# A change to a kernel

A Trainium2 kernel in Tile for eight cores. Each change is traced through the code before it is run; then its result is given, and at the end why.

## The inputs

From the reference program:

~~~python
kernel_name = 'mk_seq_preln_d1_jaxref_r4_21166e'
_drawn_inputs = setup_float32
def setup_float32(seed: int=0):
    np.random.seed(seed)
    _w = jnp.asarray
    def _L0_attn_setup():
        import jax, jax.numpy as jnp
        import numpy as np
        N_EMBED = 512
        N_HEAD = 16
        HEAD_DIM = N_EMBED // N_HEAD
        BATCH, SEQ = (2, 512)
        def _rotate_half(t):
            d = t.shape[-1] // 2
            x1, x2 = (t[..., :d], t[..., d:])
            return jnp.concatenate([-x2, x1], axis=-1)
        key = jax.random.key(0)
        k1, k2, k3 = jax.random.split(key, 3)
        x = jax.random.normal(k1, (BATCH, SEQ, N_EMBED), dtype=jnp.float32)
        w_attn = jax.random.normal(k2, (N_EMBED, (N_HEAD + 2) * HEAD_DIM), dtype=jnp.float32) * N_EMBED ** (-0.5)
        w_out = jax.random.normal(k3, (N_EMBED, N_EMBED), dtype=jnp.float32) * N_EMBED ** (-0.5)
        return {'x': x, 'w_attn': w_attn, 'w_out': w_out}
    _L0_attn_in = _L0_attn_setup()
    def _L0_ffn_setup():
        import jax, jax.numpy as jnp
        import numpy as np
        SEQ, BS, D, F, E = (256, 2, 512, 512, 8)
        key = jax.random.key(0)
        ks = jax.random.split(key, 8)
        s = 0.02
        return {'hidden_states': jax.random.normal(ks[0], (SEQ, BS, D), jnp.float32), 'router_w': jax.random.normal(ks[1], (D, E), jnp.float32) * s, 'gate_w': jax.random.normal(ks[2], (E, D, F), jnp.float32) * s, 'up_w': jax.random.normal(ks[3], (E, D, F), jnp.float32) * s, 'down_w': jax.random.normal(ks[4], (E, F, D), jnp.float32) * s, 'shared_gate_w': jax.random.normal(ks[5], (D, F), jnp.float32) * s, 'shared_up_w': jax.random.normal(ks[6], (D, F), jnp.float32) * s, 'shared_down_w': jax.random.normal(ks[7], (F, D), jnp.float32) * s}
    _L0_ffn_in = _L0_ffn_setup()
    _d = {'L0_attn_x': _L0_attn_in['x'], 'L0_attn_w_attn': _L0_attn_in['w_attn'], 'L0_attn_w_out': _L0_attn_in['w_out'], 'L0_ffn_router_w': _L0_ffn_in['router_w'], 'L0_ffn_gate_w': _L0_ffn_in['gate_w'], 'L0_ffn_up_w': _L0_ffn_in['up_w'], 'L0_ffn_down_w': _L0_ffn_in['down_w'], 'L0_ffn_shared_gate_w': _L0_ffn_in['shared_gate_w'], 'L0_ffn_shared_up_w': _L0_ffn_in['shared_up_w'], 'L0_ffn_shared_down_w': _L0_ffn_in['shared_down_w']}
    _x0 = _d['L0_attn_x']
    _d['L0_attn_x'] = jax.random.normal(jax.random.fold_in(jax.random.key(0), 1), (8, 512, 512), dtype=_x0.dtype)
    del _x0
    return _d
def setup_float32(seed=0):
    import zlib
    import numpy as np
    out = dict(_drawn_inputs(seed))
    spreads = {}
    factors = {'L0_ffn_router_w': 2.862,
     'L0_ffn_gate_w': 2.704,
     'L0_ffn_up_w': 2.676,
     'L0_ffn_down_w': 2.676}
    for name, (base, spread) in spreads.items():
        noise = np.random.default_rng([zlib.crc32(name.encode()), seed]).standard_normal(out[name].shape)
        drawn = base * np.exp(spread * noise) if base else spread * noise
        out[name] = jnp.asarray(drawn.astype(out[name].dtype))
    for name, factor in factors.items():
        out[name] = (out[name] * factor).astype(out[name].dtype)
    return out
def setup_inputs():
    return {k: jnp.asarray(v).astype(jnp.bfloat16) for k, v in setup_float32(0).items()}
~~~

## The kernel

This version passes the check below. Parts that the changes do not touch are left out, as marked.

~~~python
import contextlib
import ml_dtypes
import numpy as np
import concourse.bass as bass
import concourse.tile as tile
from concourse import mybir
from concourse.libnrt import PhysicalAddress, get_dma_mask_from_physical, logical_to_physical_core_id
BF = mybir.dt.bfloat16
F32 = mybir.dt.float32
I32 = mybir.dt.int32
I16 = mybir.dt.int16
ACT = mybir.ActivationFunctionType
ALU = mybir.AluOpType
AX = mybir.AxisListType
# ... lines 15 to 28 left out
def _consts():
# ... lines 30 to 36 left out
    ident = np.eye(128)
# ... lines 38 to 47 left out
    mats = np.concatenate([ident, tri, ones, sel.reshape(128, 160), msk, base], axis=1).astype(bf)
    w8 = np.tile(np.tile(8.0 - np.arange(8), 4)[None, :], (128, 1))
# ... lines 50 to 53 left out
    f32 = np.concatenate([ident, w8, part, ab, np.full((128, 4), EPS), np.full((128, 4), -0.5), base, np.ones((128, 8))], axis=1).astype(np.float32)
    slots = np.tile(np.arange(NSLOT)[None, :], (128, 1)).astype(np.int16)
    return trig, mats, f32, slots
class Banks:
    def __init__(self, banks, **names):
        self.banks, self.names, self.turn = banks, names, {}
    def tile(self, shape, dtype, name, bufs=None):
        i = self.turn[name] = self.turn.get(name, -1) + 1
        b = self.banks[self.names[name][i % len(self.names[name])]]
        if dtype != F32:
            b = b.bitcast(dtype)
        n = int(np.prod(shape[1:]))
        b = b[:, 0:n]
        if len(shape) == 3:
            b = b.rearrange("p (a n) -> p a n", a=shape[1])
        if len(shape) == 4:
            b = b.rearrange("p (a b n) -> p a b n", a=shape[1], b=shape[2])
        return b
def kernel(tc, ins, outs):
# ... lines 73 to 80 left out
    with tc.tile_pool(name="const", bufs=1) as cp, tc.tile_pool(name="wts", bufs=1) as wp, tc.tile_pool(name="keep", bufs=1) as kp, contextlib.ExitStack() as outer:
        hx = cp.tile([128, 8, 512], BF, name="hx")
        x_sb, hs = hx[:, 0:4, :], hx[:, 4:8, :]
# ... lines 84 to 86 left out
        wo = wp.tile([128, 4, 512], BF, name="wo")
# ... lines 88 to 90 left out
        ident, tri, ones = (mt[:, 128 * i : 128 * (i + 1)] for i in range(3))
# ... lines 92 to 95 left out
        w8 = fc32[:, 128:160].rearrange("p (t e) -> p t e", e=8)
# ... lines 97 to 101 left out
        x1 = cp.tile([128, 4, 512], F32, name="x1")
        n2 = cp.tile([128, 2, 4, 512], BF, name="n2")
        n2T = cp.tile([128, 2, 4, 512], BF, name="n2T")
        ob, xs = n2[:, 0, :, :], n2[:, 1, :, :]
        y = n2T[:, 0, :, :]
        qa = kp.tile([128, 9, 512], BF, name="qa")
        qk, attnT = qa[:, 0:5, :], qa[:, 5:9, :]
# ... lines 109 to 114 left out
        bad = kp.tile([1, 1], I32, name="bad")
        sc = kp.tile([128, 4], F32, name="sc")
        slot = kp.tile([128, 4], F32, name="slot")
        rk = kp.tile([128, 4, 8], F32, name="rk")
        first = kp.tile([128, 9], F32, name="first")
        nums = kp.tile([1, 16], I32, name="nums")
        dense = kp.tile([128, 2, 4], BF, name="dense")
        ohw = kp.tile([128, 4, 8], BF, name="ohw")
        oh = kp.tile([128, 4, 8], BF, name="oh")
# ... lines 124 to 134 stand in the diff
            rs = sp.tile([128, 1], F32, name="rs")
            nc.vector.bn_stats(out=st[:], in_=pw)
            nc.vector.bn_aggr(out=mv[:], in_=st[:])
            nc.vector.tensor_scalar(out=rs[:], in0=mv[:, 1:2], scalar1=EPS, scalar2=None, op0=ALU.add)
            nc.gpsimd.tensor_tensor(out=rs[:], in0=rs[:], in1=mhalf4[:, 0:1], op=ALU.pow)
            return mv, rs
        def ln2_shift(mv, rs, sp):
            nm = sp.tile([128, 1], F32, name="nm")
            nc.gpsimd.tensor_scalar(out=nm[:], in0=mv[:, 0:1], scalar1=rs[:], scalar2=-1.0, op0=ALU.mult, op1=ALU.mult)
            return nm
        def ln2_norm(src, mv, rs, n2f):
            nc.vector.tensor_scalar(out=n2f, in0=src, scalar1=mv[:, 0:1], scalar2=rs[:], op0=ALU.subtract, op1=ALU.mult)
            return n2f
        def ln2(tb, pw, sp):
            mv, rs = ln2_stats(pw, sp)
            nc.vector.tensor_copy(out=x1[:, tb, :], in_=pw)
            n2f = ln2_norm(x1[:, tb, :], mv, rs, G[:, 2, :].bitcast(F32))
            nc.gpsimd.tensor_copy(out=n2[:, 0, tb, :], in_=n2f)
            nc.gpsimd.tensor_tensor(out=n2[:, 1, tb, :], in0=n2f, in1=n2[:, 0, tb, :], op=ALU.subtract)
        def transp(tb, hl, pt, act):
            for dc in range(4):
                nc.tensor.transpose(pt[:, dc, :], n2[:, hl, tb, dc * 128 : (dc + 1) * 128], ident)
            if act:
                nc.scalar.copy(out=n2T[:, hl, :, tb * 128 : tb * 128 + 128], in_=pt[:])
            else:
                nc.vector.tensor_copy(out=n2T[:, hl, :, tb * 128 : tb * 128 + 128], in_=pt[:])
        def shared_gu_mm(qh, fc, p, parts=(0, 1)):
            hsl = slice(qh * 256, qh * 256 + 256)
            for i in parts:
                w = (wsg, wsu)[i]
                for dc in range(4):
                    nc.tensor.matmul(p[:, i, :], lhsT=w[:, dc, fc * 128 : (fc + 1) * 128], rhs=n2T[:, 0, dc, hsl], start=dc == 0, stop=dc == 3)
        def shared_gu_silu(p, sp, g=None):
            g = g if g is not None else sp.tile([128, 256], F32, name="g")
            nc.scalar.activation(out=g[:], in_=p[:, 0, :], func=ACT.Silu)
            return g
        def shared_gu_act(qh, fc, p, sp, g=None):
            g = g if g is not None else shared_gu_silu(p, sp)
            nc.vector.tensor_tensor(out=hs[:, fc, qh * 256 : qh * 256 + 256], in0=g[:], in1=p[:, 1, :], op=ALU.mult)
        def shared_down(tb, dsl, pd, fcs=range(4)):
            for fc in fcs:
                nc.tensor.matmul(pd, lhsT=hs[:, fc, tb * 128 : tb * 128 + 128], rhs=wsd[:, fc, dsl], start=fc == 0, stop=False)
# ... lines 177 to 197 stand in the diff
        def ranks(ppos, base):
            for tb in range(4):
                if base:
                    nc.tensor.matmul(ppos[:, tb, :], lhsT=ones, rhs=base128, start=True, stop=False)
                for t2 in range(tb):
                    nc.tensor.matmul(ppos[:, tb, :], lhsT=ones, rhs=oh[:, t2, :], start=t2 == 0 and not base, stop=False)
                nc.tensor.matmul(ppos[:, tb, :], lhsT=tri, rhs=oh[:, tb, :], start=tb == 0 and not base, stop=True)
        def slots_fast(ppos, sp):
            t1 = sp.tile([128, 4, 8], F32, name="rt1", bufs=1)
            nc.vector.tensor_tensor(out=t1[:], in0=ppos[:], in1=oh[:], op=ALU.mult)
            nc.vector.reduce_sum(out=slot[:], in_=t1[:], axis=AX.X)
        def slots_of(r, sp):
            t1 = sp.tile([128, 4, 8], F32, name="rt1", bufs=1)
            t2 = sp.tile([128, 4], F32, name="rt2", bufs=1)
            nc.vector.tensor_scalar(out=t1[:], in0=r[:], scalar1=0.0, scalar2=None, op0=ALU.is_ge)
            nc.vector.tensor_tensor(out=ohw[:], in0=t1[:], in1=oh[:], op=ALU.mult)
            nc.vector.tensor_scalar(out=t1[:], in0=r[:], scalar1=float(CAP), scalar2=None, op0=ALU.is_lt)
            nc.vector.tensor_tensor(out=ohw[:], in0=t1[:], in1=ohw[:], op=ALU.mult)
            nc.vector.tensor_tensor(out=t1[:], in0=base, in1=r[:], op=ALU.add)
            nc.vector.tensor_tensor(out=t1[:], in0=t1[:], in1=ohw[:], op=ALU.mult)
            nc.vector.reduce_sum(out=slot[:], in_=t1[:], axis=AX.X)
            nc.vector.reduce_sum(out=t2[:], in_=ohw[:], axis=AX.X)
            nc.vector.tensor_scalar(out=t2[:], in0=t2[:], scalar1=-BIG, scalar2=BIG, op0=ALU.mult, op1=ALU.add)
            nc.vector.tensor_tensor(out=slot[:], in0=slot[:], in1=t2[:], op=ALU.add)
        def firsts(pc):
            nc.vector.tensor_tensor_scan(out=first[:, 1:9], data0=ones8, data1=pc, initial=0.0, op0=ALU.mult, op1=ALU.add)
            nc.vector.tensor_scalar(out=nums[:, 8:16], in0=first[0:1, 0:8], scalar1=512.0, scalar2=None, op0=ALU.min)
        def dense_slots(oh, sp):
            t1 = sp.tile([128, 4, 8], F32, name="rt3", bufs=1)
            t2 = sp.tile([128, 8], F32, name="rt4", bufs=1)
            t3 = sp.tile([128, 4], F32, name="rt5", bufs=1)
            nc.vector.tensor_tensor(out=t2[:], in0=first[:, 0:8], in1=base[:, 0, :], op=ALU.subtract)
            nc.vector.tensor_tensor(out=t1[:], in0=t2[:].unsqueeze(1).broadcast_to([128, 4, 8]), in1=oh[:], op=ALU.mult)
            nc.vector.reduce_sum(out=t3[:], in_=t1[:], axis=AX.X)
# ... lines 232 to 241 stand in the diff
                for tb in range(4):
                    nc.vector.tensor_scalar(out=G[:, tb, hsl], in0=sl16[:, hsl], scalar1=slot[:, tb : tb + 1], scalar2=None, op0=ALU.is_equal)
        def shaped(ap, e, dyn):
            return ap.shape_from_register(nc.tensor.shape_register(e)) if dyn else ap
        def gather(bank, halves=(0, 1), dyn=False):
            for half in halves:
                for dc in range(4):
                    pg = bank(half * 4 + dc)
                    for e in range(half * 4, half * 4 + 4):
                        for tb in range(4):
                            nc.tensor.matmul(shaped(pg[:, e % 4 * CAP : e % 4 * CAP + CAP], e, dyn), lhsT=xs[:, tb, dc * 128 : (dc + 1) * 128], rhs=shaped(G[:, tb, e * CAP : e * CAP + CAP], e, dyn), start=tb == 0, stop=tb == 3)
                    nc.scalar.copy(out=xg[:, dc, half * 512 : half * 512 + 512], in_=pg)
        def slot_rows(prow):
            for tb in range(4):
                for i in range(2):
                    nc.tensor.matmul(prow[:, tb, :], lhsT=dense[:, i, tb : tb + 1].broadcast_to([128, 128]), rhs=ident, start=i == 0, stop=i == 1)
            nc.scalar.copy(out=slotrow, in_=prow.rearrange("p a b -> p (a b)"))
        def build_s():
            for k in range(4):
                nc.vector.tensor_scalar(out=S[:, k, :], in0=slotrow, scalar1=partid[:, k : k + 1], scalar2=None, op0=ALU.is_equal)
        def trouble(pc, sp):
            om = sp.tile([1, 1], F32, name="om", bufs=1)
            nc.vector.reduce_max(out=om[:], in_=pc[0:1, :], axis=AX.X)
            nc.vector.scalar_tensor_tensor(out=om[:], in0=om[:], scalar=float(CAP), in1=flag[:], op0=ALU.is_gt, op1=ALU.add)
            nc.vector.scalar_tensor_tensor(out=om[:], in0=first[0:1, 8:9], scalar=512.0, in1=om[:], op0=ALU.is_gt, op1=ALU.add)
            nc.vector.tensor_scalar(out=bad[:], in0=om[:], scalar1=0.5, scalar2=None, op0=ALU.is_gt)
        def load_nums(o, engine):
            return nc.values_load_multi_w_load_instructions(nums[0:1, o : o + 8], engines=[engine], min_val=0, max_val=512, skip_runtime_bounds_check_because="clamped when written")[1]
        def load_rest():
            nc.sync.dma_start(out=wo[:], in_=ins["L0_attn_w_out"][:, :].rearrange("(c p) n -> p c n", p=128))
# ... lines 272 to 280 left out
        with contextlib.ExitStack() as stack:
            sp = outer.enter_context(tc.tile_pool(name="fr", bufs=2))
            stack.enter_context(tc.manual_schedule())
            attn = stack.enter_context(contextlib.ExitStack())
            ap = attn.enter_context(tc.tile_pool(name="att", bufs=1))
            pp = outer.enter_context(tc.tile_pool(name="attp", bufs=1, space=PSUM))
            ring = stack.enter_context(contextlib.ExitStack())
            pr = ring.enter_context(tc.tile_pool(name="ringp", bufs=3, space=PSUM))
# ... lines 289 to 295 left out
            for tb in range(4):
                nc.sync.dma_start(out=x_sb[:, tb, :], in_=xv[:, tb, :])
# ... lines 298 to 308 left out
            for _ in range(7):
                pw = ps_tile()
                nc.tensor.matmul(pw[:, 0, :], lhsT=wu[:, 0:128], rhs=wu[:], start=True, stop=True)
# ... lines 312 to 356 left out
            pmm = pp.tile([128, 512], F32, name="pzo")
# ... lines 358 to 367 left out
                p = pp.tile([128, 512], F32, name="pm")
# ... lines 369 to 383 left out
            prs = pp.tile([128, 512], F32, name="pzo")
# ... lines 385 to 391 left out
            u1 = ap.tile([128, 512], F32, name="t1", bufs=2)
            u2 = ap.tile([128, 512], F32, name="t2", bufs=2)
            a0, b0 = u1[:, 0:256], u2[:, 0:256]
            nc.vector.tensor_tensor(out=t1[:], in0=pk[:, 0, :], in1=cosT, op=ALU.mult)
            nc.vector.tensor_tensor(out=t2[:, H[0]], in0=pk[:, 1, H[0]], in1=sinT[:, H[0]], op=ALU.mult)
            nc.vector.tensor_tensor(out=t1[:, H[0]], in0=t1[:, H[0]], in1=t2[:, H[0]], op=ALU.add)
            nc.vector.stream_shuffle(out=b0, in_=p0, mask=swap)
            nc.vector.tensor_tensor(out=a0, in0=p0, in1=cosT[:, H[0]], op=ALU.mult)
            nc.vector.tensor_tensor(out=b0, in0=b0, in1=sinT[:, H[0]], op=ALU.mult)
            nc.vector.tensor_tensor(out=a0, in0=a0, in1=b0, op=ALU.add)
            nc.vector.tensor_tensor(out=qk[:, 4, H[0]], in0=t1[:, H[0]], in1=rrow[:, H[0]], op=ALU.mult)
            nc.vector.tensor_tensor(out=qk[:, 0, H[0]], in0=a0, in1=rrow[:, H[0]], op=ALU.mult)
            nc.vector.tensor_tensor(out=t2[:, H[1]], in0=pk[:, 1, H[1]], in1=sinT[:, H[1]], op=ALU.mult)
            nc.vector.tensor_tensor(out=t1[:, H[1]], in0=t1[:, H[1]], in1=t2[:, H[1]], op=ALU.add)
            nc.vector.tensor_tensor(out=qk[:, 4, H[1]], in0=t1[:, H[1]], in1=rrow[:, H[1]], op=ALU.mult)
            def tables(h):
                for o, t in ((cosR, cosT), (sinR, sinT)):
                    nc.gpsimd.tensor_tensor(out=o[:, H[h]], in0=t[:, H[h]], in1=rrow[:, H[h]], op=ALU.mult)
            tables(0)
            pv = pp.tile([128, 4, 32], F32, name="pzo")
# ... lines 412 to 415 left out
            nc.vector.tensor_tensor(out=vt[:, :, 0:32], in0=pv[:], in1=rstd[:].unsqueeze(2).broadcast_to([128, 4, 32]), op=ALU.mult)
            pTs = {}
            def scores(u):
                qh, c, kp = u
                pT = pTs[u] = ap.tile([128, 4, 2, 256], BF, name="pT", bufs=4)
                pss = [ps_tile() for _ in range(2)]
                for kk in range(2):
                    kb = 2 * kp + kk
                    for h in range(4):
                        r = slice(h * 32, h * 32 + 32)
                        nc.tensor.matmul(pss[h // 2][:, h % 2, kk * 256 : kk * 256 + 256], lhsT=qk[r, 4, kb * 128 : (kb + 1) * 128], rhs=qk[r, c, qh * 256 : qh * 256 + 256], start=True, stop=True, tile_position=(h * 32, 0))
                for hp in range(2):
                    nc.scalar.activation(out=pT[:, 2 * hp : 2 * hp + 2, :, :].rearrange("p a b q -> p (a b q)"), in_=pss[hp][:].rearrange("p a q -> p (a q)"), func=ACT.Exp, scale=SCALE)
            def pv(qh, c):
                p = pp.tile([128, 512], F32, name="pzo")
# ... lines 431 to 436 left out
                rz = ap.tile([128, 2, 4], F32, name="rz", bufs=2)
                nc.vector.reciprocal(out=rz[:], in_=o[:, :, :, 32])
                an = ap.tile([128, 2, 128], BF, name="an", bufs=2)
                nc.vector.tensor_tensor(out=an[:].rearrange("p t (h d) -> p t h d", h=4), in0=o[:, :, :, 0:32], in1=rz[:].unsqueeze(3).broadcast_to([128, 2, 4, 32]), op=ALU.mult)
                held["an"] = p, an
            def pv_tr(qh, c, ts, act=False):
                p, an = held["an"]
                tt = p[:].bitcast(BF)[:, 640:896].rearrange("p (t n) -> p t n", t=2)
                for t in ts:
                    nc.tensor.transpose(tt[:, t, :], an[:, t, :], ident)
                o = qh * 256 + ts[0] * 128
                (nc.scalar.copy if act else nc.vector.tensor_copy)(out=attnT[:, c, o : o + 128 * len(ts)], in_=tt[:, ts[0] : ts[-1] + 1, :])
            fill, held = {}, {}
            def at(i, f):
                fill.setdefault(i, []).append(f)
            def rope(c, qh):
                rope_el(c, qh, rope_mm(c, qh))
            def check_sq(c):
                sq = held[c] = ap.tile([128, 512], BF, name=f"sq{c}")
                src = qk[:, c, :]
                nc.gpsimd.tensor_tensor(out=sq[:], in0=src, in1=src, op=ALU.mult)
            def check_max(pn):
                for c in range(5):
                    nc.tensor.matmul(pn[0:32, :], lhsT=sel[:, c, :], rhs=held[c][:], start=c == 0, stop=c == 4)
                mx = held["mx"] = sp.tile([32, 1], F32, name="mx", bufs=1)
                nc.vector.reduce_max(out=mx[:], in_=pn[0:32, :], axis=AX.X)
            def check_flag_mm(pf):
                nc.tensor.matmul(pf[0:1, 0:32], lhsT=held["mx"][:], rhs=ident32[0:32, 0:32], start=True, stop=True)
            def check_flag(pf):
                mr = sp.tile([1, 2], F32, name="mr", bufs=1)
                nc.vector.reduce_max(out=mr[:, 0:1], in_=pf[0:1, 0:16], axis=AX.X)
                nc.vector.tensor_tensor(out=mr[:, 1:2], in0=pf[0:1, 16:17], in1=mr[:, 0:1], op=ALU.mult)
# ... lines 469 to 477 stand in the diff
                nc.gpsimd.tensor_tensor(out=n2[:, 1, tb, :], in0=n2f, in1=n2[:, 0, tb, :], op=ALU.subtract)
            def post_tr(tb):
                p = pp.tile([128, 512], F32, name="pm")[:].bitcast(BF).rearrange("p (a c n) -> p a c n", a=2, c=4)
                for hl in range(2):
                    for dc in range(4):
                        nc.tensor.transpose(p[:, hl, dc, :], n2[:, hl, tb, dc * 128 : (dc + 1) * 128], ident)
                nc.vector.tensor_copy(out=n2T[:, :, :, tb * 128 : tb * 128 + 128], in_=p)
            def shared_gu(qh, fc):
                p = pp.tile([128, 2, 256], F32, name="pm")
                shared_gu_mm(qh, fc, p)
                shared_gu_act(qh, fc, p, sp)
            for i, c, qh in ((0, 1, 0), (1, 2, 0), (3, 3, 0), (4, 0, 1), (5, 1, 1), (7, 2, 1), (8, 3, 1)):
                at(i, lambda c=c, qh=qh: rope(c, qh))
# ... lines 491 to 503 stand in the diff
                if i > 8:
                    if i % 2:
                        pv_tr(*units[i - 2][0:2], (0, 1))
                    else:
                        pv(*units[i - 1][0:2])
                for f in fill.get(i, ()):
                    f()
                if 0 < i <= 8 and i % 2 == 0:
                    pv(*units[i - 1][0:2])
                if 1 < i <= 8 and i % 2:
                    pv_tr(*units[i - 2][0:2], (0, 1))
            wus = ap.tile([128, 1], BF, name="wus")
            nc.scalar.activation(out=wus[:], in_=wue[:], func=ACT.Silu)
            pv(1, 3)
# ... lines 518 to 530 stand in the diff
            rw = mp.tile([128, 7, 2], BF, name="rw")
# ... lines 532 to 596 stand in the diff
                    pgu = []
                    for w, n in ((weg, "pg"), (weu, "pu")):
                        p = pp.tile([128, 4, CAP], F32, name=n, bufs=2)
                        for fc in range(4):
                            for dc in range(4):
                                nc.tensor.matmul(shaped(p[:, fc, :], e, dyn), lhsT=w[e][:, dc, fc * 128 : (fc + 1) * 128], rhs=shaped(xg[:, dc, e * CAP : e * CAP + CAP], e, dyn), start=dc == 0, stop=dc == 3)
                        pgu.append(p)
                    g = n2T[:, 1, e % 2, :].rearrange("p (a n) -> p a n", a=4)
                    nc.scalar.activation(out=g, in_=pgu[0][:], func=ACT.Silu)
                    nc.vector.tensor_tensor(out=he[:, e, :, :], in0=g, in1=pgu[1][:], op=ALU.mult)
                    if after and e in after:
                        after[e]()
            def down_e(dh, e, py, start, dyn):
                for i in range(2):
                    d = (2 * dh + i) * 128
                    for fc in range(4):
                        nc.tensor.matmul(shaped(py[i], e, dyn), lhsT=wed[e][:, fc, d : d + 128], rhs=shaped(he[:, e, fc, :], e, dyn), start=fc == 0, stop=fc == 3)
                nc.scalar.copy(out=yT[:, 2 * dh, bass.ds(start[0][e], CAP)], in_=py[0])
# ... lines 615 to 618 left out
            def turn_h(dh, h, pt):
                for k in range(2):
                    for i in range(2):
                        nc.tensor.transpose(pt[:, k, i, :], yT[:, 2 * dh + i, (2 * h + k) * 128 : (2 * h + k + 1) * 128], ident)
                (nc.scalar.copy if h else nc.vector.tensor_copy)(out=y[:, 2 * h : 2 * h + 2, dh * 256 : dh * 256 + 256], in_=pt[:].rearrange("p k i n -> p k (i n)"))
# ... lines 624 to 626 left out
            def combine_mm(dh, tb, pa, ks, new):
                for k in ks:
                    nc.tensor.matmul(pa, lhsT=S[:, k, tb * 128 : (tb + 1) * 128], rhs=y[:, k, dh * 256 : dh * 256 + 256], start=new and k == 0, stop=k == 3)
            def combine_add(dh, tb, pa, dst):
                dsl = slice(dh * 256, dh * 256 + 256)
                nc.vector.tensor_tensor(out=dst[:, tb, dsl], in0=pa, in1=x1[:, tb, dsl], op=ALU.add)
            def combine(dh, tb, dst, pp, shared):
                pa = pp.tile([128, 256], F32, name="pa", bufs=2)[:]
                if shared:
                    shared_down(tb, slice(dh * 256, dh * 256 + 256), pa)
                combine_mm(dh, tb, pa, range(4), not shared)
                combine_add(dh, tb, pa, dst)
# ... lines 639 to 643 left out
            def finish(cc):
                for arm in tc.SwitchCoreId([ENG.Pool, ENG.SP], n=256):
# ... lines 646 to 648 left out
                    if me:
                        cc.remote_dma(rw[:, me - 1, :], mt[:, 0:2], remote_sem=cc.sems[-1], pid=root.pnc, routing_id=root.rid, dma_engine_mask=get_dma_mask_from_physical(arm.pa.phys, root.phys))
                        for k, (dh, tb) in enumerate(chunks):
                            dsl = slice(dh * 256, dh * 256 + 256)
                            cc.remote_dma(rv[:, me - 1, tb, dsl], ob[:, tb, dsl], remote_sem=cc.sems[k], pid=root.pnc, routing_id=root.rid, dma_engine_mask=get_dma_mask_from_physical(arm.pa.phys, root.phys))
                    else:
# ... lines 655 to 657 left out
                        for k, (dh, tb) in enumerate(chunks):
                            dsl = slice(dh * 256, dh * 256 + 256)
                            cc.wait_inc(cc.sems[k], inc, acquire=[rv[:, :, tb, dsl]])
                            nc.sync.dma_start(out=out[1:8, tb * 128 : (tb + 1) * 128, dsl].rearrange("r p d -> p r d"), in_=rv[:, :, tb, dsl])
            pp = Banks(bank, pg=(0, 1), pu=(2, 3), py0=(4, 0), py1=(5, 2), pt=(1, 3), pa=(6, 7), pm=(0, 1), ptt=(2, 3), po=(4, 5), pc=(4,))
            def store(dh, tb):
                dsl = slice(dh * 256, dh * 256 + 256)
                nc.scalar.dma_start(out=out[0, tb * 128 : (tb + 1) * 128, dsl], in_=ob[:, tb, dsl])
            def experts_slow():
                start = load_nums(8, ENG.Activation), load_nums(8, ENG.DVE)
                gate_up(pp, False)
                slot_rows(pp.tile([128, 4, 128], F32, name="pa", bufs=2)[:])
                build_s()
                for dh in range(2):
                    down(dh, pp, start, False)
                    turn(dh, pp)
# ... lines 674 to 686 stand in the diff
                        combine_mm(dh, tb, pa[dh, tb], ks, False)
                        if ks[-1] == 3:
                            combine_add(dh, tb, pa[dh, tb], ob)
                    def dn(dh, e):
                        down_e(dh, e, pys[dh][e % 2], start, True)
                    sd(0, 0)
                    for e in range(NE):
# ... lines 694 to 713 stand in the diff
                    store(0, 2)
                    sd(1, 0)
                    for e in (6, 7):
                        dn(1, e)
                    store(0, 3)
                    sd(1, 1)
                    turn_h(1, 0, pts[1][0])
                    turn_h(1, 1, pts[1][1])
                    sd(1, 2)
# ... lines 723 to 726 left out
                    sd(1, 3)
# ... lines 728 to 731 left out
            with tc.collective(replica_groups=groups, shared_outs=[rv[:], rw[:]], sems=len(chunks) + 1) as cc:
                with tc.If(bv > 0, preferred_fallthrough_block=False) as cmp:
                    with tc.tile_pool(name="slows", bufs=1) as sp:
                        for c in range(4):
                            for h in range(4):
                                r = slice(h * 32, h * 32 + 32)
                                for qb in range(4):
                                    qsl = slice(qb * 128, qb * 128 + 128)
                                    p1 = pp.tile([128, 512], F32, name="pm")
                                    nc.tensor.matmul(p1[:], lhsT=qk[r, c, qsl], rhs=qk[r, 4, :], start=True, stop=True, tile_position=(h * 32, 0))
                                    m = sp.tile([128, 1], F32, name="m")
                                    nc.vector.reduce_max(out=m[:], in_=p1[:], axis=AX.X)
                                    nm = sp.tile([128, 1], F32, name="nm")
                                    nc.vector.tensor_scalar(out=nm[:], in0=m[:], scalar1=-SCALE, scalar2=None, op0=ALU.mult)
                                    pe = G[:, 0, :].bitcast(F32)
                                    z = sp.tile([128, 1], F32, name="z")
                                    nc.scalar.activation(out=pe[:], in_=p1[:], func=ACT.Exp, scale=SCALE, bias=nm[:], accum_out=z[:])
# ... lines 749 to 751 left out
                                    nc.vector.tensor_scalar(out=pb[:], in0=pe[:], scalar1=rzz[:], scalar2=None, op0=ALU.mult)
                                    pt = pp.tile([128, 4, 128], BF, name="ptt")
                                    for kb in range(4):
                                        nc.tensor.transpose(pt[:, kb, :], pb[:, kb * 128 : (kb + 1) * 128], ident)
# ... lines 756 to 760 left out
                                    nc.vector.tensor_copy(out=attnT[r, c, qsl], in_=po[r, :])
                        for tb in range(4):
                            pw = pp.tile([128, 512], F32, name="pm")
                            outproj(tb, pw[:])
                            ln2(tb, pw[:], sp)
                            for hl in range(2):
                                transp(tb, hl, pp.tile([128, 4, 128], BF, name="pm"), False)
                        for qh in range(2):
                            for fc in range(4):
                                p = pp.tile([128, 2, 256], F32, name="pm")
                                shared_gu_mm(qh, fc, p)
                                shared_gu_act(qh, fc, p, sp, shared_gu_silu(p, sp, G[:, 3, 0:512].bitcast(F32)))
# ... lines 773 to 783 stand in the diff
                        pc = pp.tile([128, 8], F32, name="pc")
                        counts(pc[:], ohw)
                        firsts(pc[:])
                        dense_slots(ohw, sp)
                        gather(lambda k: pp.tile([128, 512], F32, name="pa", bufs=2)[:])
                    with tc.For_i(0, ROUNDS - 1, 1):
                        nc.vector.tensor_scalar(out=rk[:], in0=rk[:], scalar1=-float(CAP), scalar2=None, op0=ALU.add)
                        with tc.tile_pool(name="ovs", bufs=1) as sp:
                            route_round(sp, pp)
                            slot_rows(pp.tile([128, 4, 128], F32, name="pa")[:])
# ... lines 794 to 796 left out
                            for dh in range(2):
                                down(dh, pp, start, False)
                                turn(dh, pp)
                                for tb in range(4):
                                    combine(dh, tb, x1, pp, False)
                    with tc.tile_pool(name="rss", bufs=1) as sp:
                        nc.vector.tensor_scalar(out=rk[:], in0=rk[:], scalar1=float(CAP * (ROUNDS - 1)), scalar2=None, op0=ALU.add)
# ... lines 804 to 809 left out
~~~

## The check

Each version is built for the chip and then run in the instruction-level simulator with its race detector on. The run must end, and the outputs must be finite and agree with the reference within bounds. A version can fail by a data race, a semaphore race, a deadlock, NaN or inf, wrong values, a read of memory that it has not written, or a refusal by the build. The simulator fills memory that was never written with NaN and refuses most reads of bytes that still belong to an earlier tile. Tile gives a tile its slot at its first write; tiles of one tag take their slots in the order in which the code first writes them, while other ready work may be reordered; a deadlock over slots is found when the kernel is built. The race detector takes semaphore waits and drains, with what follows from them, as order. Queue order serves between TensorE's matmuls and transposes, except in the row-tile case below; on another engine it does not order a compute instruction's write after an earlier compute instruction's read, whatever the distance. It also counts as data races, when nothing orders them, two engines on one PSUM bank and 32-partition quadrant, reads included; two matmuls from different row tiles of one tiling mode into one bank and quadrant; and two Pool instructions in which different Q7 cores both read or both write the same 16 partitions, the cores being counted from each operand's start partition. A wait on an engine's compute instruction covers its earlier compute instructions. Most reads of SBUF or PSUM bytes last written under another tensor's name are refused, padding included.

## Change 1, to the kernel above

~~~diff
--- before.py
+++ after.py
@@ -124,11 +124,12 @@
         G = kp.tile([128, 4, NSLOT], BF, name="G")
         he = G[:].rearrange("p a n -> p (a n)").rearrange("p (e f s) -> p e f s", e=NE, f=4)
         xg = kp.tile([128, 4, NSLOT], BF, name="xg")
-        def outproj(tb, pw):
-            tsl = slice(tb * 128, tb * 128 + 128)
-            for c in range(4):
-                nc.tensor.matmul(pw, lhsT=attnT[:, c, tsl], rhs=wo[:, c, :], start=c == 0, stop=False)
-            nc.tensor.matmul(pw, lhsT=ident, rhs=x_sb[:, tb, :], start=False, stop=True)
+        def outproj(tb, pw, add=True, steps=range(5)):
+            for i in steps:
+                if i:
+                    nc.tensor.matmul(pw, lhsT=attnT[:, i - 1, tb * 128 : tb * 128 + 128], rhs=wo[:, i - 1, :], start=i == 1 and not add, stop=i == 4)
+                elif add:
+                    nc.tensor.matmul(pw, lhsT=ident, rhs=x_sb[:, tb, :], start=True, stop=False)
         def ln2_stats(pw, sp):
             st = sp.tile([128, 6], F32, name="st")
             mv = sp.tile([128, 2], F32, name="mv")
@@ -177,21 +178,25 @@
         def logits(pl, tb):
             for i in range(8):
                 nc.tensor.matmul(pl[:, tb, :], lhsT=n2T[:, i // 4, i % 4, tb * 128 : (tb + 1) * 128], rhs=wr[:, i % 4, :], start=i == 0, stop=i == 7)
-        def route_a(pl, sp, ties):
+        def route_fast(pl, tbs, sp):
+            mxl = sp.tile([128, 2], F32, name="mxl", bufs=2)
+            nc.vector.reduce_max(out=mxl[:], in_=pl[:, tbs, :], axis=AX.X)
+            nc.vector.tensor_tensor(out=oh[:, tbs, :], in0=pl[:, tbs, :], in1=mxl[:].unsqueeze(2).broadcast_to([128, 2, 8]), op=ALU.is_equal)
+            nc.scalar.activation(out=sc[:, tbs], in_=mxl[:], func=ACT.Tanh, scale=0.5)
+        def sigm(tbs):
+            nc.vector.tensor_scalar(out=sc[:, tbs], in0=sc[:, tbs], scalar1=0.5, scalar2=0.5, op0=ALU.mult, op1=ALU.add)
+        def route_slow(pl, sp):
             mxl = sp.tile([128, 4], F32, name="mxl", bufs=1)
             nc.vector.reduce_max(out=mxl[:], in_=pl[:], axis=AX.X)
             nc.scalar.activation(out=sc[:], in_=mxl[:], func=ACT.Tanh, scale=0.5)
             mxb = mxl[:].unsqueeze(2).broadcast_to([128, 4, 8])
-            if ties:
-                eq = sp.tile([128, 4, 8], F32, name="eq", bufs=1)
-                nc.vector.tensor_tensor(out=eq[:], in0=pl[:], in1=mxb, op=ALU.is_equal)
-                nc.vector.tensor_tensor(out=eq[:], in0=eq[:], in1=w8, op=ALU.mult)
-                em = sp.tile([128, 4], F32, name="em", bufs=1)
-                nc.vector.reduce_max(out=em[:], in_=eq[:], axis=AX.X)
-                nc.vector.tensor_tensor(out=oh[:], in0=em[:].unsqueeze(2).broadcast_to([128, 4, 8]), in1=w8, op=ALU.is_equal)
-            else:
-                nc.vector.tensor_tensor(out=oh[:], in0=pl[:], in1=mxb, op=ALU.is_equal)
-            nc.vector.tensor_scalar(out=sc[:], in0=sc[:], scalar1=0.5, scalar2=0.5, op0=ALU.mult, op1=ALU.add)
+            eq = sp.tile([128, 4, 8], F32, name="eq", bufs=1)
+            nc.vector.tensor_tensor(out=eq[:], in0=pl[:], in1=mxb, op=ALU.is_equal)
+            nc.vector.tensor_tensor(out=eq[:], in0=eq[:], in1=w8, op=ALU.mult)
+            em = sp.tile([128, 4], F32, name="em", bufs=1)
+            nc.vector.reduce_max(out=em[:], in_=eq[:], axis=AX.X)
+            nc.vector.tensor_tensor(out=oh[:], in0=em[:].unsqueeze(2).broadcast_to([128, 4, 8]), in1=w8, op=ALU.is_equal)
+            sigm(slice(0, 4))
         def counts(pc, oh):
             for tb in range(4):
                 nc.tensor.matmul(pc, lhsT=ones, rhs=oh[:, tb, :], start=tb == 0, stop=tb == 3)
@@ -232,10 +237,11 @@
             nc.vector.tensor_tensor(out=t3[:], in0=t3[:], in1=slot[:], op=ALU.add)
             nc.vector.tensor_copy(out=dense[:, 0, :], in_=t3[:])
             nc.vector.tensor_tensor(out=dense[:, 1, :], in0=t3[:], in1=dense[:, 0, :], op=ALU.subtract)
-        def make_xs():
-            nc.gpsimd.tensor_scalar(out=xs[:, 3, :], in0=n2[:, 0, 3, :], scalar1=sc[:, 3:4], scalar2=None, op0=ALU.mult)
-            for tb in range(3):
+        def make_xs(tb, engine):
+            if engine is nc.scalar:
                 nc.scalar.activation(out=xs[:, tb, :], in_=n2[:, 0, tb, :], func=ACT.Copy, scale=sc[:, tb : tb + 1])
+            else:
+                engine.tensor_scalar(out=xs[:, tb, :], in0=n2[:, 0, tb, :], scalar1=sc[:, tb : tb + 1], scalar2=None, op0=ALU.mult)
         def build_g():
             for h in range(2):
                 hsl = slice(h * NSLOT // 2, (h + 1) * NSLOT // 2)
@@ -469,9 +475,9 @@
                 nc.vector.tensor_scalar(out=flag[:], in0=mr[:, 1:2], scalar1=(SAFE / SCALE) ** 2, scalar2=None, op0=ALU.is_gt)
             def post_out(tb):
                 pw = pp.tile([128, 512], F32, name="pm")
-                outproj(tb, pw[:])
-                held["ln", tb] = ln2_stats(pw[:], sp)
-                nc.vector.tensor_copy(out=x1[:, tb, :], in_=pw[:])
+                outproj(tb, pw[:], False)
+                nc.vector.tensor_tensor(out=x1[:, tb, :], in0=pw[:], in1=x_sb[:, tb, :], op=ALU.add)
+                held["ln", tb] = ln2_stats(x1[:, tb, :], sp)
             def post_norm(tb):
                 n2f = ln2_norm(x1[:, tb, :], *held["ln", tb], ap.tile([128, 512], F32, name="t1", bufs=2)[:])
                 nc.gpsimd.tensor_copy(out=n2[:, 0, tb, :], in_=n2f)
@@ -491,13 +497,15 @@
             at(0, lambda: tables(1))
             for i, c in ((2, 4), (6, 0), (7, 1), (9, 2), (9, 3)):
                 at(i, lambda c=c: check_sq(c))
-            at(10, lambda: post_out(0))
+            at(9, lambda: post_out(0))
+            at(10, lambda: post_norm(0))
             at(11, lambda: post_out(1))
-            at(12, lambda: post_norm(0))
+            at(12, lambda: post_tr(0))
+            at(12, lambda: post_norm(1))
             at(13, lambda: check_max(pp.tile([128, 512], F32, name="pm")[:]))
-            at(13, lambda: post_norm(1))
-            at(14, lambda: post_tr(0))
-            at(15, lambda: post_tr(1))
+            at(14, lambda: post_tr(1))
+            at(15, lambda: held.update(o2=pp.tile([128, 512], F32, name="pm")))
+            at(15, lambda: outproj(2, held["o2"][:], True, range(4)))
             units = [(qh, c, kp) for qh in range(2) for c in range(4) for kp in range(2)]
             for i, u in enumerate(units):
                 scores(u)
@@ -518,13 +526,12 @@
             ring.close()
             pq = outer.enter_context(tc.tile_pool(name="postp", bufs=1, space=PSUM))
             bank = [pq.tile([128, 512], F32, name=f"b{i}")[:] for i in range(6)]
-            bank += [pp.tile([128, 512], F32, name=n)[:] for n in ("pm", "pzo")]
+            outproj(3, bank[5], True, range(4))
+            pv_tr(1, 3, (0, 1))
+            bank += [held["o2"][:], pp.tile([128, 512], F32, name="pzo")[:]]
             pair = [b.rearrange("p (a n) -> p a n", a=2) for b in bank]
             half = [b.bitcast(BF)[:, 0:512].rearrange("p (c n) -> p c n", c=4) for b in bank]
             small = [b[:, 0:32].rearrange("p (t e) -> p t e", e=8) for b in bank]
-            shared_gu_mm(0, 0, pair[0])
-            pv_tr(1, 3, (0,), True)
-            pv_tr(1, 3, (1,))
             attn.close()
             mp = outer.enter_context(tc.tile_pool(name="moe", bufs=1))
             rv = mp.tile([128, 7, 4, 512], BF, name="rv")
@@ -532,65 +539,75 @@
             for e in range(EARLY, NE):
                 wed.append(mp.tile([128, 4, 512], BF, name=f"wed{e}"))
                 nc.sync.dma_start(out=wed[e][:], in_=ins["L0_ffn_down_w"][e, :, :].rearrange("(c p) n -> p c n", p=128))
-            shared_gu_act(0, 0, pair[0], sp)
-            outproj(2, bank[4])
-            s2 = ln2_stats(bank[4], sp)
-            nc.scalar.copy(out=x1[:, 2, :], in_=bank[4])
+            shared_gu_mm(0, 0, pair[0], (0,))
+            outproj(2, bank[6], True, (4,))
+            s2 = ln2_stats(bank[6], sp)
+            nc.scalar.copy(out=x1[:, 2, :], in_=bank[6])
             d2 = ln2_shift(*s2, sp)
-            outproj(3, bank[5])
+            outproj(3, bank[5], True, (4,))
             s3 = ln2_stats(bank[5], sp)
             nc.scalar.copy(out=x1[:, 3, :], in_=bank[5])
             d3 = ln2_shift(*s3, sp)
+            shared_gu_mm(0, 0, pair[0], (1,))
             shared_gu_mm(0, 1, pair[1])
-            shared_gu_mm(0, 2, pair[2])
-            pl = small[6]
-            logits(pl, 0)
-            logits(pl, 1)
+            g0 = shared_gu_silu(pair[0], sp)
             f2 = ln2_norm(x1[:, 2, :], *s2, G[:, 0, :].bitcast(F32))
             nc.scalar.activation(out=n2[:, 0, 2, :], in_=x1[:, 2, :], func=ACT.Identity, scale=s2[1][:], bias=d2[:])
             nc.gpsimd.tensor_tensor(out=n2[:, 1, 2, :], in0=f2, in1=n2[:, 0, 2, :], op=ALU.subtract)
             f3 = ln2_norm(x1[:, 3, :], *s3, G[:, 1, :].bitcast(F32))
             nc.scalar.activation(out=n2[:, 0, 3, :], in_=x1[:, 3, :], func=ACT.Identity, scale=s3[1][:], bias=d3[:])
+            pl = small[6]
+            logits(pl, 0)
+            logits(pl, 1)
+            shared_gu_mm(0, 2, pair[2], (0,))
+            transp(2, 0, half[7], False)
+            shared_gu_mm(0, 2, pair[2], (1,))
+            transp(3, 0, half[4], True)
+            route_fast(pl, slice(0, 2), sp)
             nc.vector.tensor_tensor(out=n2[:, 1, 3, :], in0=f3, in1=n2[:, 0, 3, :], op=ALU.subtract)
-            transp(2, 0, half[0], True)
+            sigm(slice(0, 2))
+            for tb in (0, 1):
+                make_xs(tb, nc.gpsimd)
             shared_gu_mm(0, 3, pair[3], (0,))
-            transp(3, 0, half[7], True)
+            transp(2, 1, half[7], True)
+            g1 = shared_gu_silu(pair[1], sp)
+            shared_gu_act(0, 0, pair[0], sp, g0)
+            transp(3, 1, half[4], False)
             shared_gu_mm(0, 3, pair[3], (1,))
-            transp(2, 1, half[0], True)
-            transp(3, 1, half[7], False)
-            ths = [shared_gu_silu(pair[fc], sp) for fc in (1, 2)]
+            shared_gu_act(0, 1, pair[1], sp, g1)
             logits(pl, 2)
             logits(pl, 3)
-            route_a(pl, sp, False)
-            make_xs()
+            shared_gu_mm(1, 0, pair[5], (0,))
+            route_fast(pl, slice(2, 4), sp)
+            g2 = shared_gu_silu(pair[2], sp)
+            g3 = shared_gu_silu(pair[3], sp)
             ppos, pc = small[6], bank[6][:, 64:72]
             counts(pc, oh)
             ranks(ppos, True)
             check_flag_mm(bank[6][:, 128:256])
+            sigm(slice(2, 4))
+            for tb in (2, 3):
+                make_xs(tb, nc.scalar)
             nc.vector.tensor_scalar(out=nums[:, 0:8], in0=pc[0:1, :], scalar1=1.0, scalar2=float(CAP), op0=ALU.max, op1=ALU.min)
             slots_fast(ppos, sp)
             build_g()
-            for fc in (1, 2):
-                shared_gu_act(0, fc, pair[fc], sp, ths[fc - 1])
-            shared_gu_mm(1, 0, pair[0])
-            shared_gu_mm(1, 1, pair[7])
+            shared_gu_mm(1, 0, pair[5], (1,))
+            shared_gu_mm(1, 1, pair[4])
             num = load_nums(0, ENG.PE)
             for e in (0, 4):
                 nc.tensor.move_shape([nc.tensor.shape_register(e + i) for i in range(4)], [[(1, num[e + i])] for i in range(4)])
-            gather(lambda k: bank[4 + k % 2], (0,), True)
+            gbank = lambda k: bank[(1, 7, 0)[k % 3]]
+            gather(gbank, (0,), True)
             firsts(pc)
             check_flag(bank[6][:, 128:256])
             trouble(pc, sp)
-            gather(lambda k: bank[4 + k % 2], (1,), True)
             dense_slots(oh, sp)
-            shared_gu_act(0, 3, pair[3], sp)
-            shared_gu_act(1, 0, pair[0], sp)
-            shared_gu_act(1, 1, pair[7], sp)
-            shared_gu_mm(1, 2, pair[1])
-            shared_gu_mm(1, 3, pair[2])
-            for fc in (2, 3):
-                shared_gu_act(1, fc, pair[fc - 1], sp)
-            slot_rows(bank[7].rearrange("p (a b) -> p a b", a=4))
+            gather(gbank, (1,), True)
+            shared_gu_act(0, 2, pair[2], sp, g2)
+            shared_gu_act(0, 3, pair[3], sp, g3)
+            shared_gu_act(1, 0, pair[5], sp)
+            shared_gu_act(1, 1, pair[4], sp)
+            slot_rows(bank[6].rearrange("p (a b) -> p a b", a=4))
         if True:
             def gate_up(pp, dyn, after=None):
                 for e in range(NE):
@@ -674,13 +691,14 @@
                     for tb in range(4):
                         combine(dh, tb, ob, pp, True)
                         store(dh, tb)
+            fr = sp
             def experts_fast():
                 with tc.manual_schedule():
                     start = load_nums(8, ENG.Activation), load_nums(8, ENG.DVE)
                     gate_up(pp, True, {0: build_s})
-                    pa = {(dh, tb): bank[b][:, 0:256] for dh, bs in ((0, (6, 7, 4, 5)), (1, (6, 7, 0, 2))) for tb, b in enumerate(bs)}
+                    pa = {(dh, tb): bank[b][:, 0:256] for dh, bs in ((0, (6, 7, 6, 7)), (1, (4, 5, 0, 2))) for tb, b in enumerate(bs)}
                     pys = [[[bank[b][:, 0:CAP] for b in (4, 5)], [bank[b][:, 0:CAP] for b in (0, 2)]], [[bank[b][:, 0:CAP] for b in (0, 2)], [bank[b][:, 0:CAP] for b in (1, 3)]]]
-                    pts = [[bank[b].bitcast(BF)[:, 0:512].rearrange("p (a b n) -> p a b n", a=2, b=2) for b in bs] for bs in ((1, 3), (4, 5))]
+                    pts = [[bank[b].bitcast(BF)[:, 0:512].rearrange("p (a b n) -> p a b n", a=2, b=2) for b in bs] for bs in ((1, 3), (6, 7))]
                     def sd(dh, tb, fcs=range(4)):
                         shared_down(tb, slice(dh * 256, dh * 256 + 256), pa[dh, tb], fcs)
                     def comb(dh, tb, ks=range(4)):
@@ -694,20 +712,26 @@
                         dn(0, e)
                         if e % 2 == 0:
                             sd(0, 1, (e // 2,))
-                    sd(0, 2)
+                    shared_gu_mm(1, 2, pair[4], (0,))
                     turn_h(0, 0, pts[0][0])
                     turn_h(0, 1, pts[0][1])
-                    sd(0, 3)
+                    shared_gu_mm(1, 2, pair[4], (1,))
+                    g2 = shared_gu_silu(pair[4], fr)
                     for ks in ((0, 1), (2, 3)):
                         for tb in (0, 1):
                             comb(0, tb, ks)
+                    shared_gu_act(1, 2, pair[4], fr, g2)
+                    shared_gu_mm(1, 3, pair[5])
+                    shared_gu_act(1, 3, pair[5], fr)
                     for e in (0, 1):
                         dn(1, e)
                     store(0, 0)
+                    sd(0, 2)
                     comb(0, 2)
                     for e in (2, 3):
                         dn(1, e)
                     store(0, 1)
+                    sd(0, 3)
                     comb(0, 3)
                     for e in (4, 5):
                         dn(1, e)
@@ -773,11 +797,12 @@
                         pl = pp.tile([128, 4, 8], F32, name="ptt")
                         for tb in range(4):
                             logits(pl, tb)
-                        route_a(pl, sp, True)
+                        route_slow(pl, sp)
                         ppos = pp.tile([128, 4, 8], F32, name="ptt")
                         ranks(ppos, False)
                         nc.vector.tensor_copy(out=rk[:], in_=ppos[:])
-                        make_xs()
+                        for tb in range(4):
+                            make_xs(tb, nc.scalar)
                     def route_round(sp, pp):
                         slots_of(rk, sp)
                         build_g()
~~~

### Trace

1. Hunks in order.
- `outproj` gains `add` and `steps`; the residual matmul becomes step 0.
- `route_a` splits into `route_fast` (two blocks per call, tag `mxl`, `bufs=2`), `sigm` and `route_slow`.
- `make_xs` takes one block and an engine.
- `post_out` adds `x_sb` on Vector and takes statistics from `x1`.
- The fill schedule moves; `held["o2"]` is a `pm` tile holding a partial outproj of block 2.
- After `ring.close()`, `bank[5]` takes a partial outproj of block 3; `bank[6]` is the `o2` tile and `bank[7]` a fresh `pzo` tile.
- The routing section reorders work over banks 0 to 7; `gather` rotates over banks 1, 7, 0; `slot_rows` moves to bank 6.
- `experts_fast` takes over `shared_gu_mm(1, 2)` and `(1, 3)` on banks 4 and 5, with new `pa` and `pts` banks and pool `fr`.
- The slow path calls the new helpers.

2. `outproj` flags. With `add=False`, i=0 does nothing, i=1 has `start=True` and i=4 has `stop=True`. With `add=True`, i=0 starts, i=1..3 accumulate and the separate `(4,)` call stops. The Trainium skill's PSUM page says that a second start in one bank and quadrant clears the bits of an open group. Bank 5 between its two calls receives nothing else, and the `o2` bank receives nothing until `outproj(2, bank[6], True, (4,))`; `logits(pl, 0)` comes after that. Both groups stay whole.

3. Do the partial outprojs read `attnT` early? `post_out(0)` at i=9 needs qh=0, c=3. At i=8 `pv(*units[7][0:2])` is pv(0,3), and at i=9 `pv_tr(0,3)` stands before the fills. At i=15 `pv_tr(*units[13][0:2])` is (1,2), again before the fills, so steps 1 to 3 of block 2 find c=0..2 written. Step 4 (c=3) comes after `pv_tr(1, 3, (0, 1))`.

4. `pm` has one slot. From i=9 on its order is post_out(0) at 9, post_out(1) at 11, post_tr(0) at 12, check_max at 13, post_tr(1) at 14, o2 at 15. Each earlier tile's reader is written before the next first write, and `post_norm` takes `t1`, not `pm`. No cycle over slots appears. `check_max` at 13 has all five squares, the last two from i=9.

5. `xs` is `n2[:, 1]`. `make_xs(0/1, nc.gpsimd)` overwrites low halves that `post_tr` transposed at 12 and 14. Blocks 2 and 3 are overwritten after `transp(2, 1, ...)` and `transp(3, 1, ...)`. Operands of the Pool instruction are all SBUF, so the ban on PSUM does not bite. `sc[:, 0:2]` is finished by `sigm(slice(0, 2))` first.

6. Tag `g`, two slots: g0 and g1 are both consumed by `shared_gu_act(0, 0, ...)` and `(0, 1, ...)` before `g2` and `g3` are written. Later pairs release in the same order. `fr = sp` binds the outer pool before the `slows` pool rebinds `sp`.

7. Does `turn_h` destroy input of the moved shared work? `y` is `n2T[:, 0]`. For dh=0 `turn_h` writes columns 0:256; `shared_gu_mm(1, fc)` reads `hsl` = 256:512. For dh=1 the write to 256:512 comes after `shared_gu_mm(1, 3, pair[5])`. The ranges are disjoint where it matters. Whether unseen lines place other buffers over `wsg` or `wsu` cannot be read here.

8. `slot_rows(bank[6])` overwrites ppos, pc and the flag block. `slots_fast`, `firsts(pc)`, `check_flag` and `trouble(pc, sp)` are all written earlier, so those values are used up.

9. `gather` with dyn. `pg = bank(half * 4 + dc)` gives, for half 0, k=0..3: banks 1, 7, 0, 1; for half 1, k=4..7: banks 7, 0, 1, 7. Each matmul writes `shaped(pg[:, e % 4 * CAP : ...], e, dyn)`, only `num[e]` columns of an expert's CAP columns. Four experts fill 512 columns, so CAP is 128. `nums` is clamped to 1..128 by `scalar1=1.0, scalar2=float(CAP)`. Then `nc.scalar.copy(..., in_=pg)` reads all 512 columns, so the tail of every expert's range is read without being written by this gather. The question is who wrote those tails in each bank.

10. Bank 1: `shared_gu_mm(0, 1, pair[1])` wrote 2 × 256 = 512 fp32 columns. Bank 0: both parts of `pair[0]`, 512 columns. Both tails hold finite old data under the same tile name.

11. Bank 7: the tile is the new `pp.tile([128, 512], F32, name="pzo")`, a tile distinct from the `p` of pv(1,3). Before the gather it is written only by `transp(2, 0, half[7], False)` and `transp(2, 1, half[7], True)`. `half` is `b.bitcast(BF)[:, 0:512]`, 512 bf16 elements, 1024 bytes, fp32 columns 0:256. Columns 256:512 get no write under this tile's name. Before the change bank 7 took `shared_gu_mm(1, 1, pair[7])`, and the gather used banks 4 and 5, each filled whole by an outproj; now (1,1) goes to `pair[4]` and slot_rows to bank 6.

12. First trip to bank 7: half 0, dc=1. Experts 2 and 3 write columns 256:256+num[2] and 384:384+num[3]. For the copy to be covered, both would have to be 128. The 512 tokens split over eight experts average 64, so counts of at least 128 for experts 2 and 3, then also 6 and 7 in the half 1 trips, are most unlikely. The uncovered columns still belong to earlier `pzo` tiles, such as `pmm` and the pv tiles. ScalarE's copy reads them regardless of whether the later dyn matmuls would ignore the resulting `xg` columns. That access is one the check refuses.

13. Remaining places. `pa` (0,2),(0,3) reuse banks 6 and 7 after `comb(0, 0)` and `comb(0, 1)` read them. `pts[1]` on banks 6 and 7 comes after comb(0,2) and comb(0,3). `pa` (1,0),(1,1) on 4 and 5 follow the Silu and multiply of `pair[4]` and `pair[5]`. No further fault shows.

14. Weighing: orders, groups and slots hold on the printed lines. The one fault is the full-width copy from bank 7, whose upper half this tile never received. It does not depend on the schedule and precedes any output. The forecast is a refused read of another tile's bytes at the gather's second copy.

Verdict before the run: it reads memory that it has not written, or goes out of bounds (chance of passing: 4 in 100).

### Result

The version read memory that it had not written, or went out of bounds.

~~~text
concourse.bass_interp.WorkerFailure: Worker process crashed during simulation: 1 (exit code 1), 2 (exit code 1), 3 (exit code 1), 4 (exit code 1), 5 (exit code 1), 6 (exit code 1), 7 (exit code 1), 8 (exit code 1)
Worker 1 raised RuntimeError: Attempt to read data for psum tensor pzo_1071 (id: 78) accessed memory that's potentially conflicting with
- pzo_314 (line 390, id: 17)
- pzo_1017 (line 436, id: 71)
(The other workers' errors are in this exception's `raised`, and on stde
~~~

## Why change 1 failed

Another version passed the same check. Against the failing version:

~~~diff
--- before.py
+++ after.py
@@ -577,7 +577,7 @@
             shared_gu_act(0, 1, pair[1], sp, g1)
             logits(pl, 2)
             logits(pl, 3)
-            shared_gu_mm(1, 0, pair[5], (0,))
+            shared_gu_mm(1, 0, pair[7], (0,))
             route_fast(pl, slice(2, 4), sp)
             g2 = shared_gu_silu(pair[2], sp)
             g3 = shared_gu_silu(pair[3], sp)
@@ -591,12 +591,12 @@
             nc.vector.tensor_scalar(out=nums[:, 0:8], in0=pc[0:1, :], scalar1=1.0, scalar2=float(CAP), op0=ALU.max, op1=ALU.min)
             slots_fast(ppos, sp)
             build_g()
-            shared_gu_mm(1, 0, pair[5], (1,))
+            shared_gu_mm(1, 0, pair[7], (1,))
             shared_gu_mm(1, 1, pair[4])
             num = load_nums(0, ENG.PE)
             for e in (0, 4):
                 nc.tensor.move_shape([nc.tensor.shape_register(e + i) for i in range(4)], [[(1, num[e + i])] for i in range(4)])
-            gbank = lambda k: bank[(1, 7, 0)[k % 3]]
+            gbank = lambda k: bank[(1, 5, 0)[k % 3]]
             gather(gbank, (0,), True)
             firsts(pc)
             check_flag(bank[6][:, 128:256])
@@ -605,7 +605,7 @@
             gather(gbank, (1,), True)
             shared_gu_act(0, 2, pair[2], sp, g2)
             shared_gu_act(0, 3, pair[3], sp, g3)
-            shared_gu_act(1, 0, pair[5], sp)
+            shared_gu_act(1, 0, pair[7], sp)
             shared_gu_act(1, 1, pair[4], sp)
             slot_rows(bank[6].rearrange("p (a b) -> p a b", a=4))
         if True:
~~~

The rule comes from the message and the check's text: most reads of bytes last written under another tensor's name are refused. After the change, `bank[7]` is a new `pzo` tile. Before the gather only `transp(2, 0, half[7], False)` and `transp(2, 1, half[7], True)` write it: 512 bf16 elements, fp32 columns 0:256.

`gbank` sends k=1 there. With `dyn`, experts 2 and 3 write only `num[e]` columns from 256 and 384, yet `nc.scalar.copy(... in_=pg)` reads all 512. The uncovered columns still belong to older `pzo` tiles, as the message says of `pzo_1071` against `pzo_314` and `pzo_1017`. It does not name the reader; on the printed lines this copy alone reads columns that this tile never wrote, and the repair takes the copy off bank 7.

In the passing kernel the same copy read banks 4 and 5, which `outproj` had filled whole. The repair gathers through bank 5, filled whole by `outproj(3, ...)`, and moves `shared_gu_mm(1, 0)` to bank 7, whose two parts write every column that is read. The gather's tails in bank 5 are still stale, so the repair satisfies the ownership check rather than removing stale values.

By the code a chip would likely not be harmed: fast-path matmuls read `xg` through `shaped(...)`, so the tails are not used. Not run on a chip.

The trace in hindsight. Steps 9 to 12 decided it; the cause was right. Recounted: k=0..7 gives banks 1, 7, 0, 1, 7, 0, 1, 7, and `half` covers fp32 columns 0:256.

Step 12 is false in "such as `pmm`": counting through the diff's offsets, the message's two lines fall on `prs` and on the tile in `pv`, and `pmm` is not listed.

The token average of 64 is arithmetic, but that experts 2 and 3 do not both reach 128 was an estimate; the failure bears out that at least one of them fell short. Step 12's "then also 6 and 7" is not needed: had the k=1 trip written columns 256:512 whole, the later trips to bank 7 would have read this tile's own bytes. The passing version keeps the partial outprojs, moved shared work and bank reuse of steps 2 to 8 and 13, which settles those for the simulator only. Step 7 left `wsg` and `wsu` placement to unseen lines.

To carry over. When a gather with run-time column counts is moved to other PSUM banks and its copy reads the full width, check that each bank's current tile was already written over that whole width under its own name.
